# A change to a kernel

A Trainium2 kernel in raw Bass. Each change is traced through the code before it is run; then its result is given, and at the end why.

## The inputs

From the reference program:

~~~python
kernel_name = 'mk_gnn_resnorm_d4_gnn_r64_1907f9'
~~~

The reference program's inputs, by name, type and shape:

~~~text
x: float32 [100000, 128]
src: int32 [25000]
dst: int32 [25000]
edge_attr_128: float32 [25000, 128]
edge_weight: float32 [25000]
L0_gnn_W1: float32 [384, 128]
L0_gnn_b1: float32 [128]
L0_gnn_W2: float32 [128, 128]
L0_gnn_b2: float32 [128]
L0_gnn_U1: float32 [256, 128]
L0_gnn_ub1: float32 [128]
L0_gnn_U2: float32 [128, 128]
L0_gnn_ub2: float32 [128]
L0_gnn_ln_w: float32 [128]
L0_gnn_ln_b: float32 [128]
L1_gnn_W1_l: float32 [128, 128]
L1_gnn_b1: float32 [128]
L1_gnn_W1_r: float32 [128, 128]
L1_gnn_W2_l: float32 [128, 128]
L1_gnn_b2: float32 [128]
L1_gnn_W2_r: float32 [128, 128]
L2_gnn_W1: float32 [128, 128]
L2_gnn_b1: float32 [128]
L2_gnn_W2: float32 [128, 128]
L2_gnn_b2: float32 [128]
L3_gnn_kernel: float32 [128, 128]
L3_gnn_kernel1: float32 [128, 128]
L3_gnn_kernel2: float32 [128, 128]
L3_gnn_gamma: float32 [128]
L3_gnn_beta: float32 [128]
~~~

## The kernel

This version passes the check below. Parts that the changes do not touch are left out, as marked.

~~~python
from contextlib import ExitStack
import concourse.bass as bass
from concourse import mybir
ALU = mybir.AluOpType
ACT = mybir.ActivationFunctionType
AX = mybir.AxisListType
F32 = mybir.dt.float32
I32 = mybir.dt.int32
BF16 = mybir.dt.bfloat16
P = 128
D = 128
J = 4
# ... lines 13 to 20 left out
class Steps:
    def __init__(self, lanes, kind, names, unit=1):
        self.names, self.unit, self.lanes, self.kind = names, unit, lanes, kind
        self.base = [lane.reached[kind] for lane in lanes]
        self.sem = [lane.sems[kind] for lane in lanes]
    def done(self, name, i, b):
        n = len(self.names) * self.unit
        return self.sem[b], self.base[b] + (self.names.index(name) + 1) * self.unit + i * n
    def all(self, i, b):
        return self.done(self.names[-1], i, b)
    def close(self, b, iters):
        self.lanes[b].reached[self.kind] += iters * len(self.names) * self.unit
class Stream:
    def __init__(self, lanes, groups, chain, run, steps):
        self.slots, self.groups, self.chain, self.run, self.steps = len(lanes), groups, chain, run, steps
# ... lines 36 to 55 left out
        for back, s, b, step in table:
# ... lines 57 to 67 left out
def rows(t, j):
# ... lines 69 to 75 left out
def build(nc, x, src, dst, edge_attr, edge_weight, w, out):
    N = x.shape[0]
    E = src.shape[0]
    EG = -(-E // GR)
# ... lines 80 to 91 left out
    with ctx:
        k = K()
        def sb(name, shape, dt=F32):
            return ctx.enter_context(nc.sbuf_tensor(name, shape, dt))
        def sem(name):
            return ctx.enter_context(nc.semaphore(name))
# ... lines 98 to 123 left out
        lanes = [Lane(sem, n) for n in range(14)]
# ... lines 125 to 146 left out
        before = sb("before", [P, P])
        iota_bin = sb("iota_bin", [P, LO_CHUNKS])
        earlier = sb("earlier", [P, J, GR], BF16)
        eps = sb("eps", [P, 1])
# ... lines 151 to 174 left out
        with (
            nc.sbuf_tensor("fill", [1, 2 * P], I32) as fill,
            nc.sbuf_tensor("fill_weight", [1, P], F32) as fill_weight,
            nc.sbuf_tensor("nothing", [P, SLOTOF // P], I32) as nothing,
            nc.sbuf_tensor("bias_in", [3, 3, D], F32) as bias_in,
            nc.sbuf_tensor("bias_tmp", [3, 4, D], F32) as bias_tmp,
            nc.sbuf_tensor("bias_hi", [3, D], BF16) as bias_hi,
            nc.sbuf_tensor("centred", [P, D], F32) as centred,
            nc.sbuf_tensor("row_mean", [P, 1], F32) as row_mean,
            nc.Block() as block,
        ):
# ... lines 186 to 205 left out
            def _(dve):
# ... lines 207 to 221 left out
                for name in ("sage_b2", "gcn_b2"):
                    bias = bias_in[:, list(bias_rows).index(name), :]
# ... lines 224 to 242 left out
            def _(sp):
# ... lines 244 to 247 left out
                for j in range(J):
                    sp.dma_start(ln_w[:, j * D:(j + 1) * D], w["ln_w"].partition_broadcast(P)).then_inc(weights_in, 16)
                    sp.dma_start(ln_b[:, j * D:(j + 1) * D], w["ln_b"].partition_broadcast(P)).then_inc(weights_in, 16)
                for n, name in enumerate(bias_rows):
                    sp.dma_start(bias_in[:, n, :], w["rows"][name].partition_broadcast(3)).then_inc(weights_in, 16)
# ... lines 253 to 271 left out
        with ExitStack() as part:
            def tile(name, dt=F32, width=GR):
                return part.enter_context(nc.sbuf_tensor(name, [EG, width], dt))
# ... lines 275 to 286 left out
            sums = part.enter_context(nc.sbuf_tensor("sums", [1, EG], F32))
# ... lines 288 to 320 left out
            def _(act):
                act.wait_ge(sqrt_in, 1)
                nc.scalar.activation(tmp2[:], tmp[:], ACT.Sqrt).then_inc(act_line, 1)
            @block.vector
            def _(dve):
# ... lines 326 to 339 left out
                for n, (v, m, last) in enumerate(scans):
# ... lines 341 to 344 left out
                    if last:
                        link(dve, nc.vector.tensor_tensor_scan(sums[:], tail_rows[0:1, 1, :], tail_rows[0:1, 0, :], 0.0,
                                                               ALU.mult, ALU.add))
                        nc.vector.tensor_copy(carry[0:1, 1:EG], sums[0:1, 0:EG - 1]).then_inc(carry_row, 1)
                    else:
                        link(dve, nc.vector.tensor_tensor_scan(sums[0:1, ::-1], tail_rows[0:1, 1, ::-1],
                                                               tail_rows[0:1, 0, ::-1], 0.0, ALU.mult, ALU.add))
                        nc.vector.tensor_copy(carry[0:1, 0:EG - 1], sums[0:1, 1:EG]).then_inc(carry_row, 1)
# ... lines 353 to 384 left out
        def scatter(pool, target, idx, rows_in, j, s, limit=None):
# ... lines 386 to 388 left out
        def tiles(part, name, slots, *names, shape=(GR,), dt=F32):
            return [[part.enter_context(nc.sbuf_tensor(f"{name}_{n}{b}", [P, *shape], dt)) for b in range(slots)]
# ... lines 391 to 426 left out
        def norm_rows(target, source, moments, inv):
            for j in range(J):
                ins = nc.vector.tensor_scalar(rows(target, j), rows(source, j), moments[:, j, 0:1], inv[:, j:j + 1],
                                              ALU.subtract, ALU.mult)
            return ins
        def scale_rows(target, source, by):
            return nc.vector.tensor_tensor(target[:].rearrange("p (j f) -> p j f", j=J),
                                           source[:].rearrange("p (j f) -> p j f", j=J),
                                           by[:].unsqueeze(2).to_broadcast([P, J, D]), ALU.mult)
        def act_scale_rows(target, source, by):
            for j in range(J):
                ins = nc.scalar.activation(rows(target, j), rows(source, j), ACT.Copy, scale=by[:, j:j + 1])
            return ins
        def row_squares(squares, source, sums):
            for j in range(J):
                ins = nc.scalar.activation(rows(squares, j), rows(source, j), ACT.Square, accum_out=sums[:, j:j + 1])
# ... lines 443 to 450 stand in the diff
                def _(sp):
                    run_turns(sp, "sp", streams)
                    for s in streams:
                        for b in range(s.slots):
# ... lines 455 to 534 left out
            DV = Steps(lanes, "dve_done", [f"count{c}" for c in range(chunks)])
# ... lines 536 to 551 left out
        def bin_bases(n, chunks):
            with ExitStack() as part:
                sums = part.enter_context(nc.sbuf_tensor(f"bin_sums{n}", [P, chunks, EG], F32))
# ... lines 555 to 559 left out
                def _(dve):
# ... lines 561 to 569 left out
                    nc.vector.tensor_copy(totals[:], sums[:, :, EG - 1]).then_inc(totals_ready, 1)
# ... lines 571 to 579 left out
        def rank_stream(part, lanes, n, chunks, bank):
# ... lines 581 to 588 left out
            DV = Steps(lanes, "dve_done", [f"hot{c}" for c in range(chunks)] + [f"inner{j}" for j in range(J)] + ["rank"])
# ... lines 590 to 634 left out
            chain = [("sp", "load", 4)] + [("dve", f"hot{c}", 0.55) for c in range(chunks)]
# ... lines 636 to 639 left out
        def chain_stream(part, lanes, banks, dense):
            slots = len(lanes)
            name = "dense" if dense else "chain"
            xr, xT, hT, z, xb, x1, x2 = tiles(part, name, slots, "xr", "xT", "hT", "z", "xb", "x1", "x2")
            stats, = tiles(part, name, slots, "stats", shape=(J, 6))
            moments, = tiles(part, name, slots, "moments", shape=(J, 2))
            root, root4, sums, inv_sq, keep, keep_sq, var4 = tiles(part, name, slots, "root", "root4", "sums", "inv_sq", "keep",
                                                                   "keep_sq", "var4", shape=(J,))
            idx, = tiles(part, name, slots, "idx", shape=(J,), dt=I32)
            if dense:
                h1 = h2 = None
                squares = xT
            else:
                h1, h2, sq = tiles(part, name, slots, "h1", "h2", "sq")
                squares = sq
            x3 = z if not dense else x1
            to_table = [] if dense else ["h1_rows"]
# ... lines 657 to 669 stand in the diff
            LD = Steps(lanes, "loaded", ["x"], 16)
            ST = Steps(lanes, "stored", ["out"] if dense else ["x1", "h1", "x2", "h2", "x3"], 16)
            rows_in = LD if dense else GA
            def last_group(k, b):
                return dense and isinstance(k, int) and k * slots + b == DG - 1
# ... lines 675 to 705 left out
            def pool_part(pool, step, k, b):
                if step == "gather":
                    wait_alone(pool, *IX.all(k, b))
                    for j in range(J):
                        gather(pool, rows(xr[b], j), idx[b], x, j, GA.sem[b])
# ... lines 711 to 713 left out
                elif step == "ln0_w":
                    pool.wait_ge(*DV.done("ln0_norm", k, b))
                    nc.gpsimd.tensor_tensor(z[b][:], z[b][:], ln_w[:], ALU.mult).then_inc(PO.sem[b], 1)
                elif step == "ln0_x":
                    pool.wait_ge(*PO.done("ln0_w", k, b))
                    nc.gpsimd.tensor_tensor(z[b][:], z[b][:], xb[b][:], ALU.add).then_inc(PO.sem[b], 1)
            def pe_part(pe, step, k, b):
# ... lines 721 to 724 left out
                elif step == "upd_h":
                    pe.wait_ge(*AC.done("xT", k, b))
                    ins = features(bank, (W["upd_x"], xT[b]))
                elif step == "upd_o":
                    pe.wait_ge(*AC.done("upd_h", k, b))
                    ins = nodes(bank, "upd_b2", (W["upd_out"], hT[b]))
                elif step == "x1T":
                    pe.wait_ge(*DV.done("ln1_norm", k, b))
                    ins = to_cols(bank, x1[b])
                elif step == "sage_h":
                    pe.wait_ge(*AC.done("x1T", k, b))
                    ins = features(bank, (W["sage1_r"], xT[b]))
                elif step == "h1_rows":
                    pe.wait_ge(*AC.done("sage_h", k, b))
                    ins = to_rows(bank, hT[b])
                elif step == "sage_o":
                    pe.wait_ge(*AC.done("sage_h" if dense else "h1_rows", k, b))
                    ins = nodes(bank, "sage_b2", (W["sage2_r"], hT[b]))
                elif step == "x2T":
                    pe.wait_ge(*DV.done("ln2_norm", k, b))
                    ins = to_cols(bank, x2[b])
                elif step == "gcn_h":
                    pe.wait_ge(*AC.done("x2T", k, b))
                    ins = features(bank, (W["gcn1"], xT[b]))
                elif step == "h2_rows":
                    pe.wait_ge(*AC.done("gcn_h", k, b))
                    ins = to_rows(bank, hT[b])
                elif step == "gcn_o":
                    pe.wait_ge(*AC.done("gcn_h" if dense else "h2_rows", k, b))
                    ins = nodes(bank, "gcn_b2", (W["gcn2"], hT[b]))
                elif step == "sums":
                    pe.wait_ge(*DV.done("ln3_norm", k, b))
                    ins = feature_sums(bank, x3[b], keep[b], squares[b], keep_sq[b])
                ins.then_inc(PE.sem[b], 1)
            def act_part(act, step, k, b):
                bank = banks[b]
                if step in ("xT", "x1T", "x2T"):
                    act.wait_ge(*PE.done(step, k, b))
                    ins = nc.scalar.activation(xT[b][:], bank[:], ACT.Copy)
                elif step in ("upd_h", "sage_h", "gcn_h"):
                    act.wait_ge(*PE.done(step, k, b))
                    bias = colb[{"upd_h": "upd_b1", "sage_h": "sage_b1", "gcn_h": "gcn_b1"}[step]]
                    ins = nc.scalar.activation(hT[b][:], bank[:], ACT.Relu, bias=bias[:])
# ... lines 768 to 787 stand in the diff
                if step == "keep":
                    dve.wait_ge(*IX.all(k, b))
                    if last_group(k, b):
                        ins = nc.vector.tensor_scalar(keep[b][:], idx[b][:], 0.0, last_group_keep[:], ALU.is_lt, ALU.mult)
                    else:
                        ins = nc.vector.tensor_scalar(keep[b][:], idx[b][:], 0.0, None, ALU.is_lt)
                elif step in ("z0", "z2", "z3"):
                    made, residual = {"z0": ("upd_o", xr), "z2": ("sage_o", x1), "z3": ("gcn_o", x2)}[step]
                    dve.wait_ge(*PE.done(made, k, b))
                    ins = nc.vector.tensor_tensor(z[b][:], banks[b][:], residual[b][:], ALU.add)
                elif step in ("ln0_stats", "ln1_stats"):
                    dve.wait_ge(*(DV.done("z0", k, b) if step == "ln0_stats" else PO.done("ln0_x", k, b)))
                    ins = row_stats(stats[b], z[b])
# ... lines 801 to 825 stand in the diff
                    ins = nc.vector.tensor_tensor(bn_part[b][:], bn_part[b][:], banks[b][:, 0:2], ALU.add)
                ins.then_inc(DV.sem[b], 1)
            chain = [("sp", "load", 2.55)]
# ... lines 829 to 850 stand in the diff
                          (PE, AC, DV, PO, ST, IX, rows_in))
        def message_stream(part, lanes, banks):
            slots = len(lanes)
            sr, tr, er, sT, tT, eT, agg, xb, mask = tiles(part, "msg", slots, "sr", "tr", "er", "sT", "tT", "eT", "agg",
                                                          "xb", "mask")
            s_idx, t_idx = tiles(part, "msg", slots, "s_idx", "t_idx", shape=(J,), dt=I32)
            stats, = tiles(part, "msg", slots, "stats", shape=(J, 6))
            moments, = tiles(part, "msg", slots, "moments", shape=(J, 2))
# ... lines 859 to 867 stand in the diff
            GA = Steps(lanes, "gathered", [f"{n}{j}" for n in "st" for j in range(J)], 16)
            ST = Steps(lanes, "stored", ["x1"], 16)
            start_sums((agg,))
            def free(sp, k, b):
                wait_alone(sp, *ST.all(k, b))
            def sp_part(sp, step, k, b):
# ... lines 874 to 886 left out
                elif step == "store":
                    wait_alone(sp, *DV.done("ln1_norm", k, b))
                    sp.dma_start(dram_rows(table[X1], row), x1[b][:]).then_inc(ST.sem[b], 16)
            def pool_part(pool, step, k, b):
                if step == "gather":
                    wait_alone(pool, *IX.all(k, b))
                    for j in range(J):
                        gather(pool, rows(sr[b], j), s_idx[b], x, j, GA.sem[b])
                    for j in range(J):
                        gather(pool, rows(tr[b], j), t_idx[b], x, j, GA.sem[b])
# ... lines 897 to 899 left out
            def pe_part(pe, step, k, b):
# ... lines 901 to 904 left out
                elif step == "tT":
                    pe.wait_ge(*AC.done("sT", k, b))
                    ins = to_cols(bank, tr[b])
                elif step == "eT":
                    pe.wait_ge(*LD.all(k, b))
                    pe.wait_ge(*AC.done("tT", k, b))
                    ins = to_cols(bank, er[b])
                elif step == "msg_h":
                    pe.wait_ge(*AC.done("eT", k, b))
                    ins = features(bank, (W["msg_src"], sT[b]), (W["msg_dst"], tT[b]), (W["msg_edge"], eT[b]))
                elif step == "msg":
                    pe.wait_ge(*AC.done("msg_h", k, b))
                    ins = features(bank, (W["msg_out"], sT[b]))
                elif step == "upd_h":
                    pe.wait_ge(*DV.done("agg", k, b))
                    ins = features(bank, (W["upd_x"], tT[b]), (W["upd_agg"], agg[b]))
                elif step == "upd_o":
                    pe.wait_ge(*AC.done("upd_h", k, b))
# ... lines 923 to 931 stand in the diff
                    "sT": (sT, ACT.Copy, None), "tT": (tT, ACT.Copy, None), "eT": (eT, ACT.Copy, None),
                    "msg_h": (sT, ACT.Relu, "msg_b1"), "msg": (eT, ACT.Identity, "msg_b2"),
                    "upd_h": (sT, ACT.Relu, "upd_b1")}[step]
                more = {"bias": colb[bias][:]} if bias else {}
                nc.scalar.activation(target[b][:], banks[b][:], func, **more).then_inc(AC.sem[b], 1)
            def dve_part(dve, step, k, b):
                if step == "agg":
                    dve.wait_ge(*LD.all(k, b))
                    dve.wait_ge(*AC.done("msg", k, b))
                    carried(dve, DV, "agg", k, b, slots)
                    ins = nc.vector.tensor_tensor_scan(agg[b][:], mask[b][:], eT[b][:], agg[b - 1][:, GR - 1:GR],
                                                       ALU.mult, ALU.add)
                elif step == "z0":
                    dve.wait_ge(*PE.done("upd_o", k, b))
                    ins = nc.vector.tensor_tensor(z[b][:], banks[b][:], tr[b][:], ALU.add)
                elif step in ("ln0_stats", "ln1_stats"):
                    dve.wait_ge(*DV.done("z0" if step == "ln0_stats" else "ln0_x", k, b))
                    ins = row_stats(stats[b], z[b])
# ... lines 950 to 960 stand in the diff
                    ins = nc.vector.tensor_tensor(z[b][:], z[b][:], ln_w[:], ALU.mult)
                elif step == "ln0_x":
                    dve.wait_ge(*DV.done("ln0_w", k, b))
                    dve.wait_ge(*PO.done("xb", k, b))
                    ins = nc.vector.tensor_tensor(z[b][:], z[b][:], xb[b][:], ALU.add)
                ins.then_inc(DV.sem[b], 1)
            chain = [("sp", "load", 3), ("pool", "gather", 11), ("pool", "xb", .2), ("pe", "sT", .5), ("act", "sT", .7),
                     ("pe", "tT", .5), ("act", "tT", .7), ("pe", "eT", .5), ("act", "eT", .7), ("pe", "msg_h", 3),
# ... lines 969 to 977 stand in the diff
            slots = len(lanes)
            name = f"edge{stage}"
            gcn = stage >= 3
            hidden = stage in (1, 3)
            sr, tr, agg, v = tiles(part, name, slots, "sr", "tr", "agg", "v")
            tT = tiles(part, name, slots, "tT")[0] if stage != 3 else None
            yT, y = (sr, tr) if hidden else (None, v)
            mask, scale = tiles(part, name, slots, "mask", "scale")
            weight = tiles(part, name, slots, "weight")[0] if gcn else None
            res = tiles(part, name, slots, "res")[0] if not hidden else None
            dis_col, end_col, root, root4, sums, inv_sq, end_sq, var4 = tiles(
                part, name, slots, "dis_col", "end_col", "root", "root4", "sums", "inv_sq", "end_sq", "var4", shape=(J,))
            s_idx, o_idx = tiles(part, name, slots, "s_idx", "o_idx", shape=(J,), dt=I32)
            source = {1: X1, 2: H1, 3: X2S, 4: H2S}[stage]
# ... lines 992 to 1004 stand in the diff
            GA = Steps(lanes, "gathered", [f"s{j}" for j in range(J)], 16)
            ST = Steps(lanes, "stored", {1: ["h1"], 2: ["x2", "x2s"], 3: ["h2s"], 4: ["x3"]}[stage], 16)
            SC = Steps(lanes, "scattered", [f"out{j}" for j in range(J)], 16) if stage == 4 else None
            start_sums((agg,))
            def free(sp, k, b):
                wait_alone(sp, *ST.all(k, b))
                if stage == 4:
                    wait_alone(sp, *SC.all(k, b))
                    wait_alone(sp, *DV.all(k, b))
            def sp_part(sp, step, k, b):
# ... lines 1015 to 1017 left out
                if step == "load":
# ... lines 1019 to 1025 left out
                    sp.dma_start(scale[b][:], row_of_group(DIS if gcn else INV)).then_inc(LD.sem[b], 16)
# ... lines 1027 to 1036 left out
                elif step == "store":
                    if hidden:
                        wait_alone(sp, *AC.done("rows", k, b))
                        sp.dma_start(dram_rows(table[H1 if stage == 1 else H2S], row), y[b][:]).then_inc(ST.sem[b], 16)
                    elif stage == 2:
                        wait_alone(sp, *AC.done("by_dis", k, b))
                        sp.dma_start(dram_rows(x2_plain, row), y[b][:]).then_inc(ST.sem[b], 16)
                        sp.dma_start(dram_rows(table[X2S], row), sr[b][:]).then_inc(ST.sem[b], 16)
                    else:
                        wait_alone(sp, *DV.done("norm", k, b))
                        sp.dma_start(dram_rows(table[X3], row), y[b][:]).then_inc(ST.sem[b], 16)
            def pool_part(pool, step, k, b):
                if step == "gather":
                    wait_alone(pool, *IX.all(k, b))
                    for j in range(J):
                        gather(pool, rows(sr[b], j), s_idx[b], table[source], j, GA.sem[b])
                elif step == "scatter":
                    wait_alone(pool, *AC.done("out", k, b))
                    for j in range(J):
                        scatter(pool, out, o_idx[b], rows(sr[b], j), j, SC.sem[b], limit=N - 1)
            def pe_part(pe, step, k, b):
# ... lines 1058 to 1061 left out
                elif step == "tT":
                    pe.wait_ge(*LD.all(k, b))
                    pe.wait_ge(*DV.done("weighted" if gcn else "agg", k, b))
                    ins = to_cols(bank, tr[b])
                elif step in ("h", "o"):
                    pe.wait_ge(*DV.done("scaled" if gcn else "mean", k, b))
                    if not gcn:
                        pe.wait_ge(*AC.done("tT", k, b))
# ... lines 1070 to 1083 left out
                elif step == "sums":
                    pe.wait_ge(*DV.done("norm", k, b))
                    ins = feature_sums(bank, y[b], end_col[b], squares[b], end_sq[b])
                ins.then_inc(PE.sem[b], 1)
            def act_part(act, step, k, b):
                if step in ("tT", "h", "rows"):
                    act.wait_ge(*PE.done(step, k, b))
                    if step == "tT":
                        ins = nc.scalar.activation(tT[b][:], banks[b][:], ACT.Copy)
                    elif step == "h":
                        ins = nc.scalar.activation(yT[b][:], banks[b][:], ACT.Relu,
                                                   bias=colb["gcn_b1" if gcn else "sage_b1"][:])
                    else:
                        ins = nc.scalar.activation(y[b][:], banks[b][:], ACT.Copy)
# ... lines 1098 to 1114 stand in the diff
                if step == "weighted":
                    dve.wait_ge(*LD.all(k, b))
                    dve.wait_ge(*PE.done("sT", k, b))
                    ins = nc.vector.tensor_tensor(v[b][:], banks[b][:], weight[b][:], ALU.mult)
                elif step == "agg":
                    if gcn:
                        dve.wait_ge(*DV.done("weighted", k, b))
                    else:
                        dve.wait_ge(*LD.all(k, b))
                        dve.wait_ge(*PE.done("sT", k, b))
                    carried(dve, DV, "agg", k, b, slots)
                    ins = nc.vector.tensor_tensor_scan(agg[b][:], mask[b][:], (v[b] if gcn else banks[b])[:],
                                                       agg[b - 1][:, GR - 1:GR], ALU.mult, ALU.add)
                elif step == "self":
                    dve.wait_ge(*DV.done("agg", k, b))
                    dve.wait_ge(*PE.done("tT", k, b))
                    ins = nc.vector.tensor_tensor(v[b][:], banks[b][:], agg[b][:], ALU.add)
                elif step == "scaled":
                    dve.wait_ge(*DV.done("self", k, b))
                    ins = nc.vector.tensor_tensor(v[b][:], v[b][:], scale[b][:], ALU.mult)
                elif step == "mean":
                    dve.wait_ge(*DV.done("agg", k, b))
                    ins = nc.vector.tensor_tensor(v[b][:], agg[b][:], scale[b][:], ALU.mult)
                elif step == "h_scaled":
                    dve.wait_ge(*AC.done("h", k, b))
                    ins = nc.vector.tensor_tensor(yT[b][:], yT[b][:], scale[b][:], ALU.mult)
# ... lines 1141 to 1159 stand in the diff
                    ins = nc.vector.tensor_tensor(bn_part[b][:], bn_part[b][:], banks[b][:, 0:2], ALU.add)
                ins.then_inc(DV.sem[b], 1)
            chain = [("sp", "load", 3 if stage == 2 else 5), ("pool", "gather", 8), ("pe", "sT", .5)]
            chain += [("dve", "weighted", .9)] if gcn else []
            chain += [("dve", "agg", 1.5), ("pe", "tT", .5)]
            chain += [("dve", "self", .9), ("dve", "scaled", .8)] if gcn else [("act", "tT", .5), ("dve", "mean", .8)]
            if hidden:
                chain += [("pe", "h", 2), ("act", "h", .7)]
# ... lines 1168 to 1178 stand in the diff
                          (PE, AC, DV, LD, IX, GA, ST) + ((SC,) if SC else ()))
        def attention_stream(part, lanes, banks):
            slots = len(lanes)
            sr, dr, mask, xns, xnd, t1, t2, num, den = tiles(part, "att", slots, "sr", "dr", "mask", "xns", "xnd", "t1", "t2",
# ... lines 1183 to 1185 left out
            moments, = tiles(part, "att", slots, "moments", shape=(J, 2))
            root, inv_den = tiles(part, "att", slots, "root", "inv_den", shape=(J,))
            PE = Steps(lanes, "pe_done", ["sT", "k1", "sum1", "dT", "k2", "sum2", "den_rows", "map"])
            AC = Steps(lanes, "act_done", ["sT", "tanh1", "dT", "tanh2", "exp", "relu", "root"])
            DV = Steps(lanes, "dve_done", ["quad1", "quad2", "score", "leaky", "weighted", "num", "den", "inv_den", "z",
                                           "stats", "moments", "inv", "norm"])
# ... lines 1192 to 1205 left out
            def pool_part(pool, step, k, b):
                if step == "gather":
                    wait_alone(pool, *IX.all(k, b))
                    for t, idx in ((sr, s_idx), (dr, d_idx)):
                        for j in range(J):
                            gather(pool, rows(t[b], j), idx[b], table[X3], j, GA.sem[b])
                elif step == "scatter":
                    wait_alone(pool, *DV.done("norm", k, b))
                    for j in range(J):
                        scatter(pool, out, o_idx[b], rows(t2[b], j), j, SC.sem[b], limit=N - 1)
            def pe_part(pe, step, k, b):
# ... lines 1217 to 1220 left out
                elif step == "k1":
                    pe.wait_ge(*AC.done("sT", k, b))
# ... lines 1223 to 1244 left out
            def act_part(act, step, k, b):
                if step in ("sT", "dT"):
                    act.wait_ge(*PE.done(step, k, b))
                    ins = nc.scalar.activation((xns if step == "sT" else xnd)[b][:], banks[b][:], ACT.Identity,
                                               scale=bn_a[:], bias=bn_c[:])
# ... lines 1250 to 1259 left out
                elif step == "root":
                    act.wait_ge(*DV.done("moments", k, b))
                    ins = root_of(root[b], moments[b][:, :, 1])
                ins.then_inc(AC.sem[b], 1)
            def dve_part(dve, step, k, b):
# ... lines 1265 to 1280 left out
                elif step == "num":
                    dve.wait_ge(*LD.all(k, b))
                    dve.wait_ge(*DV.done("weighted", k, b))
# ... lines 1284 to 1302 left out
                elif step == "inv":
                    dve.wait_ge(*AC.done("root", k, b))
                    ins = nc.vector.reciprocal(root[b][:], root[b][:])
                elif step == "norm":
                    dve.wait_ge(*DV.done("inv", k, b))
                    ins = norm_rows(t2[b], dr[b], moments[b], root[b])
                ins.then_inc(DV.sem[b], 1)
            chain = [("sp", "load", 3), ("pool", "gather", 11), ("pe", "sT", .5), ("act", "sT", .7), ("pe", "k1", 1.2),
# ... lines 1311 to 1329 left out
        with ExitStack() as part:
            def tile(name, dt=F32, width=GR):
                return part.enter_context(nc.sbuf_tensor(name, [EG, width], dt))
# ... lines 1333 to 1383 left out
        with ExitStack() as part:
            def tile(name, dt=F32, width=GR):
                return part.enter_context(nc.sbuf_tensor(name, [EG, width], dt))
# ... lines 1387 to 1423 left out
        with ExitStack() as part:
            mean, square, var = (part.enter_context(nc.sbuf_tensor(n, [P, 1], F32)) for n in ("bn_mean", "bn_square", "bn_var"))
# ... lines 1426 to 1441 left out
            def _(act):
                act.wait_ge(var_ready, 1)
                nc.scalar.activation(var[:], var[:], ACT.Sqrt, bias=eps[:]).then_inc(root_ready, 1)
# ... lines 1445 to 1484 left out
~~~

## The check

Each version is built for the chip and then run in the instruction-level simulator with its race detector on. The run must end, and the outputs must be finite and agree with the reference within bounds. A version can fail by a data race, a semaphore race, a deadlock, NaN or inf, wrong values, a read of memory that it has not written, or a refusal by the build. The simulator fills memory that was never written with NaN and refuses most reads of bytes that still belong to an earlier tile.

## Change 1, to the kernel above

~~~diff
--- before.py
+++ after.py
@@ -443,8 +443,10 @@
             return ins
         def root_of(target, variance):
             return nc.scalar.activation(target[:], variance, ACT.Sqrt, bias=eps[:])
-        def root_of_sums(target, sums):
-            return nc.scalar.activation(target[:], sums[:], ACT.Sqrt, bias=eps[:], scale=1.0 / D)
+        def inv_root_of(target, variance):
+            return nc.scalar.activation(target[:], variance, ACT.Abs_reciprocal_sqrt, bias=eps[:])
+        def inv_root_of_sums(target, sums):
+            return nc.scalar.activation(target[:], sums[:], ACT.Abs_reciprocal_sqrt, bias=eps[:], scale=1.0 / D)
         def sweep(*streams):
             with nc.Block() as block:
                 @block.sync
@@ -657,13 +659,13 @@
             to_table2 = [] if dense else ["h2_rows"]
             PE = Steps(lanes, "pe_done", ["xT", "upd_h", "upd_o", "x1T", "sage_h"] + to_table + ["sage_o", "x2T", "gcn_h"]
                        + to_table2 + ["gcn_o"] + (["sums"] if dense else []))
-            AC = Steps(lanes, "act_done", ["xT", "upd_h", "ln0_root", "ln1_root", "x1T", "sage_h"] + to_table
-                       + ["ln2_squares", "ln2_root", "x2T", "gcn_h"] + to_table2 + ["ln3_squares", "ln3_root"]
-                       + (["ln4_root", "out"] if dense else []))
-            DV = Steps(lanes, "dve_done", (["keep"] if dense else []) + ["z0", "ln0_stats", "ln0_moments", "ln0_inv",
-                       "ln0_norm", "ln1_stats", "ln1_moments", "ln1_inv", "ln1_norm", "z2", "ln2_inv",
-                       "ln2_norm", "z3", "ln3_inv"] + (["inv_sq", "var4"] if dense else []) + ["ln3_norm"]
-                       + (["ln4_inv", "sums"] if dense else []))
+            AC = Steps(lanes, "act_done", ["xT", "upd_h", "ln0_inv", "ln1_inv", "x1T", "sage_h"] + to_table
+                       + ["ln2_squares", "ln2_inv", "x2T", "gcn_h"] + to_table2 + ["ln3_squares", "ln3_inv"]
+                       + (["ln4_inv", "out"] if dense else []))
+            DV = Steps(lanes, "dve_done", (["keep"] if dense else []) + ["z0", "ln0_stats", "ln0_moments",
+                       "ln0_norm", "ln1_stats", "ln1_moments", "ln1_norm", "z2",
+                       "ln2_norm", "z3"] + (["inv_sq", "var4"] if dense else []) + ["ln3_norm"]
+                       + (["sums"] if dense else []))
             PO = Steps(lanes, "pool_done", ["xb", "ln0_w", "ln0_x"])
             GA = Steps(lanes, "gathered", [f"x{j}" for j in range(J)], 16)
             IX = Steps(lanes, "listed", ["idx"], 16)
@@ -768,20 +770,21 @@
                 elif step in ("h1_rows", "h2_rows"):
                     act.wait_ge(*PE.done(step, k, b))
                     ins = nc.scalar.activation((h1 if step == "h1_rows" else h2)[b][:], bank[:], ACT.Copy)
-                elif step in ("ln0_root", "ln1_root"):
+                elif step in ("ln0_inv", "ln1_inv"):
                     act.wait_ge(*DV.done(step[:3] + "_moments", k, b))
-                    ins = root_of(root[b], moments[b][:, :, 1])
+                    ins = inv_root_of(root[b], moments[b][:, :, 1])
                 elif step in ("ln2_squares", "ln3_squares"):
                     act.wait_ge(*DV.done("z2" if step == "ln2_squares" else "z3", k, b))
                     ins = row_squares(squares[b], z[b], sums[b])
-                elif step in ("ln2_root", "ln3_root"):
+                elif step in ("ln2_inv", "ln3_inv"):
                     act.wait_ge(*AC.done(step[:3] + "_squares", k, b))
-                    ins = root_of_sums(root[b], sums[b])
-                elif step == "ln4_root":
+                    ins = inv_root_of_sums(root[b], sums[b])
+                elif step == "ln4_inv":
                     act.wait_ge(*DV.done("var4", k, b))
-                    ins = root_of_sums(root4[b], var4[b])
+                    ins = inv_root_of_sums(root4[b], var4[b])
                 elif step == "out":
-                    act.wait_ge(*DV.done("ln4_inv", k, b))
+                    act.wait_ge(*DV.done("ln3_norm", k, b))
+                    act.wait_ge(*AC.done("ln4_inv", k, b))
                     ins = act_scale_rows(z[b], x3[b], root4[b])
                 ins.then_inc(AC.sem[b], 1)
             def dve_part(dve, step, k, b):
@@ -801,25 +804,21 @@
                 elif step in ("ln0_moments", "ln1_moments"):
                     wait_alone(dve, *DV.done(step[:3] + "_stats", k, b))
                     ins = row_moments(moments[b], stats[b])
-                elif step in ("ln0_inv", "ln1_inv", "ln2_inv", "ln3_inv", "ln4_inv"):
-                    dve.wait_ge(*AC.done(step[:3] + "_root", k, b))
-                    inv = (root4 if step == "ln4_inv" else root)[b]
-                    ins = nc.vector.reciprocal(inv[:], inv[:])
                 elif step in ("ln0_norm", "ln1_norm"):
-                    dve.wait_ge(*DV.done(step[:3] + "_inv", k, b))
+                    dve.wait_ge(*AC.done(step[:3] + "_inv", k, b))
                     ins = norm_rows((z if step == "ln0_norm" else x1)[b], z[b], moments[b], root[b])
                 elif step == "ln2_norm":
-                    dve.wait_ge(*DV.done("ln2_inv", k, b))
+                    dve.wait_ge(*AC.done("ln2_inv", k, b))
                     ins = scale_rows(x2[b], z[b], root[b])
                 elif step == "inv_sq":
-                    dve.wait_ge(*DV.done("ln3_inv", k, b))
+                    dve.wait_ge(*AC.done("ln3_inv", k, b))
                     ins = nc.vector.tensor_tensor(inv_sq[b][:], root[b][:], root[b][:], ALU.mult)
                 elif step == "var4":
                     dve.wait_ge(*DV.done("inv_sq", k, b))
                     nc.vector.tensor_tensor(keep_sq[b][:], inv_sq[b][:], keep[b][:], ALU.mult)
                     ins = nc.vector.tensor_tensor(var4[b][:], inv_sq[b][:], sums[b][:], ALU.mult)
                 elif step == "ln3_norm":
-                    dve.wait_ge(*DV.done("ln3_inv", k, b))
+                    dve.wait_ge(*AC.done("ln3_inv", k, b))
                     ins = scale_rows(x3[b], z[b], root[b])
                 elif step == "sums":
                     dve.wait_ge(*PE.done("sums", k, b))
@@ -829,22 +828,21 @@
             chain += [("dve", "keep", 0.1)] if dense else [("pool", "gather", 7)]
             chain += [("pool", "xb", 0.12), ("pe", "xT", 0.5), ("act", "xT", 0.5), ("pe", "upd_h", 1.2), ("act", "upd_h", 1.2),
                       ("pe", "upd_o", 1.47), ("dve", "z0", 0.85), ("dve", "ln0_stats", 0.65), ("dve", "ln0_moments", 0.7),
-                      ("act", "ln0_root", 0.5), ("dve", "ln0_inv", 0.21), ("dve", "ln0_norm", 1.72), ("pool", "ln0_w", 1.68),
-                      ("pool", "ln0_x", 2.02), ("dve", "ln1_stats", 1.3), ("dve", "ln1_moments", 0.9), ("act", "ln1_root", 0.35),
-                      ("dve", "ln1_inv", 0.3), ("dve", "ln1_norm", 1.22)]
+                      ("act", "ln0_inv", 0.6), ("dve", "ln0_norm", 1.72), ("pool", "ln0_w", 1.68),
+                      ("pool", "ln0_x", 2.02), ("dve", "ln1_stats", 1.3), ("dve", "ln1_moments", 0.9), ("act", "ln1_inv", 0.5),
+                      ("dve", "ln1_norm", 1.22)]
             chain += [] if dense else [("sp", "x1", 0)]
             chain += [("pe", "x1T", 0.9), ("act", "x1T", 0.9), ("pe", "sage_h", 1.2), ("act", "sage_h", 1.2)]
             chain += [] if dense else [("pe", "h1_rows", .5), ("act", "h1_rows", .7), ("sp", "h1", 0)]
-            chain += [("pe", "sage_o", 2.1), ("dve", "z2", 0.85), ("act", "ln2_squares", 2.7), ("act", "ln2_root", 0.4),
-                      ("dve", "ln2_inv", 0.42), ("dve", "ln2_norm", 0.34)]
+            chain += [("pe", "sage_o", 2.1), ("dve", "z2", 0.85), ("act", "ln2_squares", 2.7), ("act", "ln2_inv", 0.6),
+                      ("dve", "ln2_norm", 0.34)]
             chain += [] if dense else [("sp", "x2", 0)]
             chain += [("pe", "x2T", 0.5), ("act", "x2T", 0.5), ("pe", "gcn_h", 0.61), ("act", "gcn_h", 0.61)]
             chain += [] if dense else [("pe", "h2_rows", .5), ("act", "h2_rows", .7), ("sp", "h2", 0)]
-            chain += [("pe", "gcn_o", 2.1), ("dve", "z3", 1.68), ("act", "ln3_squares", 1.05), ("act", "ln3_root", 0.72),
-                      ("dve", "ln3_inv", 0.36)]
-            chain += [("dve", "inv_sq", 0.2), ("dve", "var4", 0.3), ("act", "ln4_root", 0.0)] if dense else []
+            chain += [("pe", "gcn_o", 2.1), ("dve", "z3", 1.68), ("act", "ln3_squares", 1.05), ("act", "ln3_inv", 0.85)]
+            chain += [("dve", "inv_sq", 0.2), ("dve", "var4", 0.3), ("act", "ln4_inv", 0.0)] if dense else []
             chain += [("dve", "ln3_norm", 1.44)]
-            chain += [("dve", "ln4_inv", 0.17), ("pe", "sums", 0.5), ("act", "out", 1.65), ("dve", "sums", 0.5), ("sp", "out", 1.65)]\
+            chain += [("pe", "sums", 0.5), ("act", "out", 1.65), ("dve", "sums", 0.5), ("sp", "out", 1.65)]\
                 if dense else [("sp", "x3", 3)]
             return Stream(lanes, DG if dense else EG, chain, {"sp": sp_part, "pool": pool_part, "pe": pe_part, "act": act_part,
                                              "dve": dve_part, "free": free},
@@ -859,9 +857,9 @@
             root, = tiles(part, "msg", slots, "root", shape=(J,))
             z, x1 = sr, er
             PE = Steps(lanes, "pe_done", ["sT", "tT", "eT", "msg_h", "msg", "upd_h", "upd_o"])
-            AC = Steps(lanes, "act_done", ["sT", "tT", "eT", "msg_h", "msg", "upd_h", "ln0_root", "ln1_root"])
-            DV = Steps(lanes, "dve_done", ["agg", "z0", "ln0_stats", "ln0_moments", "ln0_inv", "ln0_norm", "ln0_w", "ln0_x",
-                                           "ln1_stats", "ln1_moments", "ln1_inv", "ln1_norm"])
+            AC = Steps(lanes, "act_done", ["sT", "tT", "eT", "msg_h", "msg", "upd_h", "ln0_inv", "ln1_inv"])
+            DV = Steps(lanes, "dve_done", ["agg", "z0", "ln0_stats", "ln0_moments", "ln0_norm", "ln0_w", "ln0_x",
+                                           "ln1_stats", "ln1_moments", "ln1_norm"])
             PO = Steps(lanes, "pool_done", ["xb"])
             LD = Steps(lanes, "loaded", ["edge", "mask"], 16)
             IX = Steps(lanes, "listed", ["s", "t"], 16)
@@ -923,9 +921,9 @@
                     ins = nodes(bank, "upd_b2", (W["upd_out"], sT[b]))
                 ins.then_inc(PE.sem[b], 1)
             def act_part(act, step, k, b):
-                if step in ("ln0_root", "ln1_root"):
+                if step in ("ln0_inv", "ln1_inv"):
                     act.wait_ge(*DV.done(step[:3] + "_moments", k, b))
-                    root_of(root[b], moments[b][:, :, 1]).then_inc(AC.sem[b], 1)
+                    inv_root_of(root[b], moments[b][:, :, 1]).then_inc(AC.sem[b], 1)
                     return
                 act.wait_ge(*PE.done(step, k, b))
                 target, func, bias = {
@@ -950,11 +948,8 @@
                 elif step in ("ln0_moments", "ln1_moments"):
                     wait_alone(dve, *DV.done(step[:3] + "_stats", k, b))
                     ins = row_moments(moments[b], stats[b])
-                elif step in ("ln0_inv", "ln1_inv"):
-                    dve.wait_ge(*AC.done(step[:3] + "_root", k, b))
-                    ins = nc.vector.reciprocal(root[b][:], root[b][:])
                 elif step in ("ln0_norm", "ln1_norm"):
-                    dve.wait_ge(*DV.done(step[:3] + "_inv", k, b))
+                    dve.wait_ge(*AC.done(step[:3] + "_inv", k, b))
                     ins = norm_rows((z if step == "ln0_norm" else x1)[b], z[b], moments[b], root[b])
                 elif step == "ln0_w":
                     dve.wait_ge(*DV.done("ln0_norm", k, b))
@@ -969,9 +964,9 @@
                      ("act", "msg_h", .7), ("pe", "msg", 1.2), ("act", "msg", .7), ("dve", "agg", 1.6),
                      ("pe", "upd_h", 2), ("act", "upd_h", .7), ("pe", "upd_o", 1.5), ("dve", "z0", 1),
                      ("dve", "ln0_stats", 1), ("dve", "ln0_moments", .5),
-                     ("act", "ln0_root", .5), ("dve", "ln0_inv", .3), ("dve", "ln0_norm", .8), ("dve", "ln0_w", .8),
-                     ("dve", "ln0_x", .8), ("dve", "ln1_stats", 1), ("dve", "ln1_moments", .5), ("act", "ln1_root", .5),
-                     ("dve", "ln1_inv", .3), ("dve", "ln1_norm", .8), ("sp", "store", 3)]
+                     ("act", "ln0_inv", .5), ("dve", "ln0_norm", .8), ("dve", "ln0_w", .8),
+                     ("dve", "ln0_x", .8), ("dve", "ln1_stats", 1), ("dve", "ln1_moments", .5), ("act", "ln1_inv", .5),
+                     ("dve", "ln1_norm", .8), ("sp", "store", 3)]
             return Stream(lanes, EG, chain, {"sp": sp_part, "pool": pool_part, "pe": pe_part, "act": act_part,
                                              "dve": dve_part, "free": free}, (PE, AC, DV, PO, LD, IX, GA, ST))
         def edge_stream(part, lanes, banks, stage):
@@ -992,13 +987,13 @@
             z, squares = tr, tT
             PE = Steps(lanes, "pe_done", ["sT", "tT"] + {
                 1: ["h", "rows"], 2: ["o"], 3: ["h", "rows"], 4: ["o", "sums"]}[stage])
-            AC = Steps(lanes, "act_done", {1: ["tT", "h", "rows"], 2: ["tT", "squares", "root", "by_dis"], 3: ["h", "rows"],
-                                           4: ["squares", "root", "ln4_root", "out"]}[stage])
+            AC = Steps(lanes, "act_done", {1: ["tT", "h", "rows"], 2: ["tT", "squares", "inv", "by_dis"], 3: ["h", "rows"],
+                                           4: ["squares", "inv", "ln4_inv", "out"]}[stage])
             DV = Steps(lanes, "dve_done", {
                 1: ["agg", "mean"],
-                2: ["agg", "mean", "z", "inv", "norm"],
+                2: ["agg", "mean", "z", "norm"],
                 3: ["weighted", "agg", "self", "scaled", "h_scaled"],
-                4: ["weighted", "agg", "self", "scaled", "z", "inv", "inv_sq", "var4", "norm", "ln4_inv", "sums"]}[stage])
+                4: ["weighted", "agg", "self", "scaled", "z", "inv_sq", "var4", "norm", "sums"]}[stage])
             LD = Steps(lanes, "loaded", ["t", "mask", "scale"] + (["weight"] if gcn else []) + (["res"] if not hidden else [])
                        + {2: ["dis_col"], 4: ["end_col"]}.get(stage, []), 16)
             IX = Steps(lanes, "listed", ["s"] + (["o"] if stage == 4 else []), 16)
@@ -1098,17 +1093,18 @@
                 elif step == "squares":
                     act.wait_ge(*DV.done("z", k, b))
                     ins = row_squares(squares[b], z[b], sums[b])
-                elif step == "root":
+                elif step == "inv":
                     act.wait_ge(*AC.done("squares", k, b))
-                    ins = root_of_sums(root[b], sums[b])
+                    ins = inv_root_of_sums(root[b], sums[b])
                 elif step == "by_dis":
                     act.wait_ge(*DV.done("norm", k, b))
                     ins = act_scale_rows(sr[b], y[b], dis_col[b])
-                elif step == "ln4_root":
+                elif step == "ln4_inv":
                     act.wait_ge(*DV.done("var4", k, b))
-                    ins = root_of_sums(root4[b], var4[b])
+                    ins = inv_root_of_sums(root4[b], var4[b])
                 elif step == "out":
-                    act.wait_ge(*DV.done("ln4_inv", k, b))
+                    act.wait_ge(*DV.done("norm", k, b))
+                    act.wait_ge(*AC.done("ln4_inv", k, b))
                     ins = act_scale_rows(sr[b], y[b], root4[b])
                 ins.then_inc(AC.sem[b], 1)
             def dve_part(dve, step, k, b):
@@ -1141,19 +1137,15 @@
                 elif step == "z":
                     dve.wait_ge(*PE.done("o", k, b))
                     ins = nc.vector.tensor_tensor(z[b][:], banks[b][:], res[b][:], ALU.add)
-                elif step in ("inv", "ln4_inv"):
-                    dve.wait_ge(*AC.done("root" if step == "inv" else "ln4_root", k, b))
-                    inv = (root if step == "inv" else root4)[b]
-                    ins = nc.vector.reciprocal(inv[:], inv[:])
                 elif step == "inv_sq":
-                    dve.wait_ge(*DV.done("inv", k, b))
+                    dve.wait_ge(*AC.done("inv", k, b))
                     ins = nc.vector.tensor_tensor(inv_sq[b][:], root[b][:], root[b][:], ALU.mult)
                 elif step == "var4":
                     dve.wait_ge(*DV.done("inv_sq", k, b))
                     nc.vector.tensor_tensor(end_sq[b][:], inv_sq[b][:], end_col[b][:], ALU.mult)
                     ins = nc.vector.tensor_tensor(var4[b][:], inv_sq[b][:], sums[b][:], ALU.mult)
                 elif step == "norm":
-                    dve.wait_ge(*DV.done("inv", k, b))
+                    dve.wait_ge(*AC.done("inv", k, b))
                     ins = scale_rows(y[b], z[b], root[b])
                 elif step == "sums":
                     dve.wait_ge(*PE.done("sums", k, b))
@@ -1168,11 +1160,11 @@
                 chain += [("dve", "h_scaled", .8)] if gcn else []
                 chain += [("pe", "rows", .5), ("act", "rows", .7), ("sp", "store", 3)]
             else:
-                chain += [("pe", "o", 2), ("dve", "z", 1), ("act", "squares", 1.3), ("act", "root", .4), ("dve", "inv", .3)]
+                chain += [("pe", "o", 2), ("dve", "z", 1), ("act", "squares", 1.3), ("act", "inv", .7)]
                 chain += [("dve", "inv_sq", .2), ("dve", "var4", .3)] if stage == 4 else []
                 chain += [("dve", "norm", .8)]
                 chain += [("act", "by_dis", 1), ("sp", "store", 3)] if stage == 2 else [
-                    ("sp", "store", 0), ("act", "ln4_root", .4), ("dve", "ln4_inv", .3), ("pe", "sums", .6), ("act", "out", 1),
+                    ("sp", "store", 0), ("act", "ln4_inv", .4), ("pe", "sums", .6), ("act", "out", 1),
                     ("dve", "sums", .2), ("pool", "scatter", 7)]
             return Stream(lanes, EG, chain, {"sp": sp_part, "pool": pool_part, "pe": pe_part, "act": act_part,
                                              "dve": dve_part, "free": free},
~~~

### Trace

1. Hunks in diff order.
 - Helpers: `root_of_sums` goes; `inv_root_of` and `inv_root_of_sums` arrive, both using `ACT.Abs_reciprocal_sqrt` with bias `eps`. `root_of` stays.
 - `chain_stream` lists: AC's `lnX_root` become `lnX_inv`; DV loses `ln0_inv` to `ln4_inv`.
 - `act_part`: renamed steps write `root`, `root4`; `out` gets two waits.
 - `dve_part`: five reciprocals go; norm steps and `inv_sq` wait on AC.
 - Chain table: the dve inverses are dropped and durations altered.
 - `message_stream`: the same in its lists, act, dve and chain, on `root`.
 - `edge_stream`: the same for stages 2 and 4, on `root`, `root4`.
 No tile, bank or DMA is added.

2. Is the new value what the consumers need? Before, ScalarE wrote sqrt(v+eps) into `root`, then VectorE inverted it in place. Now one ACTIVATE writes the inverse. The Trainium skill's ScalarE page gives `func(scale * in + bias)`, so the argument is sums/D + eps, or variance + eps, as before. It is nonnegative plus a positive eps, so the absolute value is inert and a zero-variance padding row gives a finite 1/sqrt(eps). `inv_sq` squares `root`, which is again 1/(v+eps). The input is SBUF fp32, the output SBUF fp32 [128,4], and the bias [128,1], the same operand kinds as `root_of`. `moments[b][:, :, 1]` is a strided read that `root_of` also took.

3. Does the build accept the function? The same skill page names `Rsqrt` and `Reciprocal` as inaccurate and steers away from them. It does not say so of `Abs_reciprocal_sqrt`, nor list it among its examples. The numerical error of the shipped table is also not stated. This remains an uncertainty; no printed line refutes the name, and normalised rows feed a tolerance check, not an exact one.

4. Do list order and chain order agree? `Steps.done` counts by index, so a mismatch would make a wait name the wrong increment. Dense AC: xT 1, upd_h 2, ln0_inv 3, ln1_inv 4, x1T 5, sage_h 6, ln2_squares 7, ln2_inv 8, x2T 9, gcn_h 10, ln3_squares 11, ln3_inv 12, ln4_inv 13, out 14. The act entries of the chain run in that same order. Dense DV: keep 1, z0 2, ln0_stats 3, ln0_moments 4, ln0_norm 5, ln1_stats 6, ln1_moments 7, ln1_norm 8, z2 9, ln2_norm 10, z3 11, inv_sq 12, var4 13, ln3_norm 14, sums 15. The chain agrees. For trip i the targets add 14i and 15i to the lane's base: counted from that base, trip 0 waits AC>=3 for ln0_norm, trip 1 AC>=17, trip 2 AC>=31.
 Non-dense drops keep, inv_sq, var4, ln4_inv, out, sums and adds the row steps at the same places in list and chain. Message DV now has 10 entries: agg, z0, ln0_stats, ln0_moments, ln0_norm, ln0_w, ln0_x, ln1_stats, ln1_moments, ln1_norm; its chain matches. Edge stage 4 DV: weighted, agg, self, scaled, z, inv_sq, var4, norm, sums, matching; AC: squares, inv, ln4_inv, out, matching. Stage 2: agg, mean, z, norm and tT, squares, inv, by_dis, matching. Each increment has its entry.

5. Read-after-write on VectorE: does a removed wait leave a VectorE producer unseen? The skill's Vector page says DRAIN alone does not make that safe. `ln0_norm` reads `moments` (VectorE), `z` and `root`. Its wait `AC.done("ln0_inv")` follows an ACT step that waited on `DV.done("ln0_moments")`, so moments and z are complete. `ln2_norm` reads `z` from z2: ln2_inv waited on ln2_squares, which waited on z2. `ln3_norm` and `inv_sq` have the same path through z3. Edge `norm` and `inv_sq` go through inv, squares, z. `var4` reads `inv_sq` behind `DV.done("inv_sq")`, and `sums` through the earlier wait on inv. Each chain is closed.

6. Dense `out` formerly waited on DV `ln4_inv`, which implied both ln3_norm and root4. Does the replacement cover both? `act.wait_ge(*DV.done("ln3_norm", k, b))` covers `x3` (x1) and the reads of `z` that `out` overwrites; `act.wait_ge(*AC.done("ln4_inv", k, b))` covers `root4` written on the same engine. Edge `out` has the same pair with `norm`, and writes `sr` from `y`. Both accesses are ordered.

7. `root` is written four times per dense trip by ACT; could a write overtake a VectorE read? ln1_inv waits on ln1_moments, after ln0_norm incremented DV. ln2_inv waits on squares, hence z2 (DV 9), after ln1_norm (8). ln3_inv goes through z3 (11), after ln2_norm (10). The next trip's ln0_inv needs DV 15+4=19, after ln3_norm at 14, and inv_sq at 12. In edge, inv of trip i+1 needs z of trip i+1, after norm of trip i. `sums`: ln3_squares needs z3, which stands behind ln2_norm's wait on ln2_inv, the reader of `sums`.

8. `root4` and `var4` across trips: var4 of trip 1 is written after `inv_sq`, behind AC>=14+12=26, so ln4_inv of trip 0 (13) has finished reading. root4 of trip 1 is written at AC 27; `out` of trip 0 was 14, and ln4_inv waits on var4 of trip 1, which stands behind AC 26. Edge: inv of trip 1 is AC 6, after out 4. Ordered.

9. PE `sums` waits only `DV.done("ln3_norm")`. It reads x3, keep, squares, keep_sq: keep_sq precedes ln3_norm on VectorE, where var4's increment (13) and ln3_norm's (14) follow it; squares came before ln3_inv, which ln3_norm waited on. Edge `sums` is the same with norm, end_sq. The diff weakens nothing there.

10. Could a cycle arise? ln4_inv (ACT) needs var4 (DVE), which precedes ln3_norm on DVE and needs only ln3_inv; `out` needs ln3_norm. All waits point to earlier chain entries, so within a lane there is none. The interleaving of lanes is in lines left out; it is driven by the chain table, and the zero duration at ln4 was there before under `ln4_root`.

11. Stale names: printed lines that remain use ln1_norm, ln0_norm, norm, by_dis, var4, all still listed. Attention keeps its own `root` and `inv` with `root_of`. Uses in left-out lines are not visible.

12. Weighing: no race, count fault or cycle follows from the printed lines. The riskiest new access is ACT `out` reading `x3` and `root4`, closed by its two waits. What is left is whether the function is accepted and accurate enough. Forecast: it passes.

Verdict before the run: it passes the check (chance of passing: 80 in 100).

### Result

The version passed the check. It also gave the right result on a Trainium2 chip.

## Why change 1 passed

A near version failed with a data race:

~~~text
RaceCondition: Single-core race (core 0)
READ(dense_x10) without proper synchronization with prior op WRITE(dense_x10) which is DVE instruction #8370, but this READ is only synchronized with DVE instructions through #8369.
Prior Instruction I-9861 : DVE TensorTensor wait:S[act_done0]>=446 out=[dt.float32@dense_x10_set:[[512, 128], [1, 512]]] in=[dt.float32@dense_z0_set:[[512, 128], [1, 512]], dt.float32@dense_root0_set:[[4, 128], [1, 4], [0, 128]]] op=AluOpType.mult  update:S[dve_done0]++1
[cut]
~~~

From that version to this one:

~~~diff
--- before.py
+++ after.py
@@ -784,4 +784,5 @@
                     ins = inv_root_of_sums(root4[b], var4[b])
                 elif step == "out":
+                    act.wait_ge(*DV.done("ln3_norm", k, b))
                     act.wait_ge(*AC.done("ln4_inv", k, b))
                     ins = act_scale_rows(z[b], x3[b], root4[b])
@@ -1103,4 +1104,5 @@
                     ins = inv_root_of_sums(root4[b], var4[b])
                 elif step == "out":
+                    act.wait_ge(*DV.done("norm", k, b))
                     act.wait_ge(*AC.done("ln4_inv", k, b))
                     ins = act_scale_rows(sr[b], y[b], root4[b])
~~~

The place most easily broken is dense `out`. Before change 1 it waited on `DV.done("ln4_inv", k, b)`. That VectorE step followed `ln3_norm` in list and chain, so one wait covered both `x3` and `root4`. Now `ln4_inv` runs on ScalarE and waits only on `var4`, which VectorE issues before `ln3_norm`. `AC.done("ln4_inv")` therefore proves DV 13 of a trip, while `ln3_norm` is DV 14.

The line that keeps `x3` right is `act.wait_ge(*DV.done("ln3_norm", k, b))`. The near version lacked it. Its message names the multiply I-9861, DVE instruction #8370, writing `dense_x10` from `dense_z0` and `dense_root0`: `scale_rows(x3[b], z[b], root[b])`, since dense `x3` is `x1`. The reader was ordered only through #8369, likely the `var4` multiply. The reader's line is cut; it is likely `out`. The wait `act_done0>=446` fits `ln3_inv` of trip 24 with base 98: 98+14*24+12.

Edge `out` has the same gap, closed by `act.wait_ge(*DV.done("norm", k, b))`; the message shows no edge race, so that half is not shown by this run. The rule, an access to what another engine wrote needs, with no barrier between, a wait reaching its producer, fits the message. The renumbered lists match their chains, so the other waits still name the right increments.

The trace in hindsight. The forecast was right. Step 6 decided it: it asked whether the two new waits replace what DV `ln4_inv` implied, and found `x3` and `root4` each covered. Step 10 also noted that `var4` precedes `ln3_norm`, the order that made the near version race.

The counts hold: dense AC has 14 entries, dense DV 15, message DV 10, and edge stage 4 AC 4. Step 7 leaves `var4` out as a later reader of `sums`; it too is ordered, since the next trip's `z2` follows it.

Step 3's doubt whether `Abs_reciprocal_sqrt` builds and is accurate enough is settled for this test by the check, and the separate chip run gave the right result. Steps 10 and 11 rested partly on left-out lines: `run_turns` and any unprinted use of the old names.

To carry over. When a step moves to another engine, list everything its old wait implied through that engine's order, here `ln3_norm` before `ln4_inv`, and check that each waiter, here `out`, still has a wait for each producer.
